# A change to a kernel

A Trainium2 kernel in raw Bass. Each change is traced through the code before it is run; then its result is given, and at the end why.

## The inputs

From the reference program:

~~~python
kernel_name = 'mk_dlrm_tower_d1_rec_r8_8c47dd'
~~~

The reference program's inputs, by name, type and shape:

~~~text
dense_ctx: float32 [2048, 16]
ids: int32 [2048, 32]
tbl_0: float32 [1000, 256]
tbl_1: float32 [1000, 256]
tbl_2: float32 [1250, 256]
tbl_3: float32 [1250, 256]
tbl_4: float32 [1000, 256]
tbl_5: float32 [1000, 256]
tbl_6: float32 [1000, 256]
tbl_7: float32 [1000, 256]
tbl_8: float32 [1000, 256]
tbl_9: float32 [12500, 256]
tbl_10: float32 [12500, 256]
tbl_11: float32 [1250, 256]
tbl_12: float32 [1250, 256]
tbl_13: float32 [1250, 256]
tbl_14: float32 [1250, 256]
tbl_15: float32 [1000, 256]
tbl_16: float32 [12500, 256]
tbl_17: float32 [1250, 256]
tbl_18: float32 [12500, 256]
tbl_19: float32 [1000, 256]
tbl_20: float32 [1000, 256]
tbl_21: float32 [1250, 256]
tbl_22: float32 [1000, 256]
tbl_23: float32 [1250, 256]
tbl_24: float32 [1000, 256]
tbl_25: float32 [12500, 256]
tbl_26: float32 [12500, 256]
tbl_27: float32 [1000, 256]
tbl_28: float32 [1250, 256]
tbl_29: float32 [12500, 256]
tbl_30: float32 [12500, 256]
tbl_31: float32 [1000, 256]
W_top1: float32 [512, 512]
b_top1: float32 [512]
W_top2: float32 [512, 256]
b_top2: float32 [256]
W_top3: float32 [256, 1]
~~~

## The kernel

This version passes the check below. Lines that stand in the diff are not repeated here, as marked.

~~~python
import concourse.bass as bass
from concourse import mybir
from contextlib import ExitStack
P = 128
D_HALVES = 2
# ... lines 6 to 16 stand in the diff
    first, side = 0, fields // 2
    while side:
        yield first, side
        first += fields // 2 * side
        side //= 2
def rows_of_w1(fields, features):
    order, rows = field_order(fields), []
    for _, side in squares(fields):
        for b in range(fields // 2 // side):
            for a in range(2 * b * side, (2 * b + 1) * side):
                for c in range((2 * b + 1) * side, (2 * b + 2) * side):
                    i, j = sorted((order[a], order[c]))
                    rows.append(i * (fields - 1) - i * (i - 1) // 2 + j - i - 1)
    return rows + list(range(len(rows), features))
def build(nc, dense_ctx, ids, ids_by_field, table_row_numbers, tables, w1, b1, w2, b2, w3, y):
    f32, i32, u32, f32r = mybir.dt.float32, mybir.dt.int32, mybir.dt.uint32, mybir.dt.float32r
    ALU, ACT = mybir.AluOpType, mybir.ActivationFunctionType
    batch, fields = ids.shape
    width = tables[0].shape[1]
    ctx_width = dense_ctx.shape[1]
    h1, h2 = w1.shape[1], w2.shape[1]
    pairs_of_fields = fields * (fields - 1) // 2
    features = pairs_of_fields + ctx_width
    tiles = batch // P
    groups = P // QUAD
    firsts = fields - 1
    bank_groups = 8
    fills = groups // bank_groups
# ... lines 45 to 75 stand in the diff
        def psum(name, shape):
            return ctx.enter_context(nc.psum_tensor(name, shape, f32))
# ... lines 78 to 104 stand in the diff
        gram_out = [gram_ps[k][:, 0:bank_groups * TILED * firsts].rearrange("p (g n) -> p g n", g=bank_groups)
                    for k in range(2)]
# ... lines 107 to 120 stand in the diff
        ident_filled = sem("ident_filled")
        ident_ready = sem("ident_ready")
        transposed = [sem(f"transposed{h}") for h in range(D_HALVES)]
        emb_copied = [sem(f"emb_copied{h}") for h in range(D_HALVES)]
        gram_done = [sem(f"gram_done{k}") for k in range(2)]
        dots_copied = [sem(f"dots_copied{k}") for k in range(2)]
        dots_spread = sem("dots_spread")
        packed_ready = [sem(f"packed_ready{k}") for k in range(2)]
        turned = [sem(f"turned{k}") for k in range(2)]
        feat_copied = [sem(f"feat_copied{k}") for k in range(2)]
        layer1_done = [sem(f"layer1_done{k}") for k in range(2)]
        hid1_copied = [sem(f"hid1_copied{k}") for k in range(2)]
        layer2_done = [sem(f"layer2_done{k}") for k in range(2)]
        hid2_copied = [sem(f"hid2_copied{k}") for k in range(2)]
        layer3_done = sem("layer3_done")
        y_copied = sem("y_copied")
        y_stored = sem("y_stored")
        def wait(eng, s, value):
            if value > 0:
                eng.wait_ge(s, value)
        block = ctx.enter_context(nc.Block())
        @block.sync
# ... lines 143 to 222 stand in the diff
                    wait(pe, y_copied, t)
                else:
                    wait(pe, hid2_copied[1], t)
                for g in range(bank_groups):
                    s = (fill * bank_groups + g) * QUAD
                    for h in range(D_HALVES):
                        for c in range(0, QUAD, TILED):
                            own = emb_t[u][:, h, s + c:s + c + TILED, :]
                            last = nc.tensor.matmul(gram_out[k][c * fields:(c + TILED) * fields, g, :],
                                                    own.rearrange("p s f -> p (s f)"), own[:, :, 0:firsts],
                                                    start=(h == 0), stop=(h == D_HALVES - 1))
                last.then_inc(gram_done[k], 1)
            def turn(t):
# ... lines 236 to 242 stand in the diff
                                               ident[:])
                    if j == k1 // 2 - 1:
                        last.then_inc(turned[k], 1)
            def layer1(t):
                for k in range(2):
                    pe.wait_ge(feat_copied[k], t + 1)
                for m in range(m1):
                    k, at = m * 2 // m1, (m % (m1 // 2)) * P
                    for i in range(k1):
                        last = nc.tensor.matmul(mlp_ps[k][:, at:at + P], w1_sb[:, i, m * P:(m + 1) * P],
                                                feat_t[:, i, :], start=(i == 0), stop=(i == k1 - 1))
                    if m % (m1 // 2) == m1 // 2 - 1:
                        last.then_inc(layer1_done[k], 1)
            def layer2(t):
                for k in range(2):
                    pe.wait_ge(hid1_copied[k], t + 1)
                for m in range(m2):
                    for i in range(m1):
                        last = nc.tensor.matmul(mlp_ps[m][:, 0:P], w2_sb[:, i, m * P:(m + 1) * P],
                                                hid1_t[:, i, :], start=(i == 0), stop=(i == m1 - 1))
                    last.then_inc(layer2_done[m], 1)
            def layer3(t):
# ... lines 265 to 323 stand in the diff
            fill = 2 * turn_of_bank + k
            eng.wait_ge(gram_done[k], t * fills_each + turn_of_bank + 1)
            for s in range(QUAD):
                own, at = slice(s * fields, (s + 1) * fields), s % TILED * firsts
                last = copy(dots[own, :, fill * bank_groups:(fill + 1) * bank_groups].rearrange("p f g -> p g f"),
# ... lines 329 to 334 stand in the diff
                    seen = dots_t[:].rearrange("p (b x) -> p b x", b=count)[:, :, 0:side * fields]
                    seen = seen.rearrange("p b (i j) -> p b i j", j=fields)[:, :, :, side:2 * side]
                    to = packed[:, first:first + count * side * side]
                    last = copy(to.rearrange("p (b i j) -> p b i j", b=count, j=side), seen)
            last.then_inc(packed_ready[who], 1)
        def turn_copy(eng, k, copy, t):
            eng.wait_ge(turned[k], t + 1)
            half = slice(k * k1 // 2, (k + 1) * k1 // 2)
            copy(feat_t[:, half, :], mlp_ps[k][:, 0:k1 // 2 * P].rearrange("p (k s) -> p k s", s=P)
                 ).then_inc(feat_copied[k], 1)
        def layer1_copy(eng, k, bias_relu, t):
            eng.wait_ge(layer1_done[k], t + 1)
            for j in range(m1 // 2):
                m = k * m1 // 2 + j
                last = bias_relu(hid1_t[:, m, :], mlp_ps[k][:, j * P:(j + 1) * P], b1_sb[:, m:m + 1])
# ... lines 350 to 355 stand in the diff
            copy = nc.vector.tensor_copy
            def bias_relu(out, x, bias):
                return nc.vector.tensor_scalar(out, x, bias, 0.0, ALU.add, ALU.max)
            def split_table(n):
                dve.wait_ge(tables_high, n + 1)
# ... lines 361 to 418 stand in the diff
            def bias_relu(out, x, bias):
                return nc.scalar.activation(out, x, ACT.Relu, bias=bias)
            def high_table(n):
# ... lines 422 to 460 stand in the diff
    from concourse.bass_utils import run_bass_kernel_spmd
    nc = bacc.Bacc("TRN2", target_bir_lowering=False, num_devices=1)
    arrays, aps = {}, {}
    for name, a in list(inputs.items()):
        a = np.ascontiguousarray(a)
        inputs[name] = a
    inputs["ids_by_field"] = np.ascontiguousarray(inputs["ids"].T)
    rows = inputs[f"tbl_{SELECTED[0]}"].shape[0] // SELECT_CHUNKS
    numbers = np.arange(rows * SELECT_CHUNKS, dtype=np.float32)
    inputs["table_row_numbers"] = numbers.reshape(rows, SELECT_CHUNKS)
    inputs["W_top1"] = inputs["W_top1"][rows_of_w1(inputs["ids"].shape[1], inputs["W_top1"].shape[0])]
    for name, a in inputs.items():
        arrays[f"in_{name}"] = a
        aps[name] = nc.dram_tensor(f"in_{name}", a.shape, mybir.dt.from_np(a.dtype), kind="ExternalInput").ap()
    batch, fields = inputs["ids"].shape
    y = nc.dram_tensor("out_y", (batch, 1), mybir.dt.float32, kind="ExternalOutput").ap()
    build(nc, aps["dense_ctx"], aps["ids"], aps["ids_by_field"], aps["table_row_numbers"],
          [aps[f"tbl_{f}"] for f in range(fields)],
          aps["W_top1"], aps["b_top1"], aps["W_top2"], aps["b_top2"], aps["W_top3"], y)
    r = run_bass_kernel_spmd(nc, [arrays], core_ids=[0])
    return r.results[0]["out_y"]
~~~

## The check

Each version is built for the chip and then run in the instruction-level simulator with its race detector on. The run must end, and the outputs must be finite and agree with the reference within bounds. A version can fail by a data race, a semaphore race, a deadlock, NaN or inf, wrong values, a read of memory that it has not written, or a refusal by the build. The simulator fills memory that was never written with NaN and refuses most reads of bytes that still belong to an earlier tile. The race detector takes semaphore waits and drains, with what follows from them, as order. Queue order serves between TensorE's matmuls and transposes, except in the row-tile case below; on another engine it does not order a compute instruction's write after an earlier compute instruction's read, whatever the distance. It also counts as data races, when nothing orders them, two engines on one PSUM bank and 32-partition quadrant, reads included; two matmuls from different row tiles of one tiling mode into one bank and quadrant; and two Pool instructions in which different Q7 cores both read or both write the same 16 partitions, the cores being counted from each operand's start partition. A wait on an engine's compute instruction covers its earlier compute instructions. Most reads of SBUF or PSUM bytes last written under another tensor's name are refused, padding included.

## Change 1, to the kernel above

~~~diff
--- before.py
+++ after.py
@@ -6,11 +6,13 @@
 QUAD = 4
 PAIR = 2
 DMA = 16
-SELECTED = (22, 24, 27, 31)
+SELECTED = (19, 20, 22, 24, 27, 31)
 SELECT_CHUNKS = 8
-RING = 8
+RING = 13
+SPRAY = 16
 TILED = 2
-SPRAY = 16
+EARLY = 2
+AHEAD = 4
 def field_order(fields):
     return [f for f in range(fields) if f not in SELECTED] + list(SELECTED)
 def squares(fields):
@@ -45,31 +47,42 @@
     fills_each = fills // 2
     k1, m1, m2 = features // P, h1 // P, h2 // P
     assert width == D_HALVES * P and features == k1 * P and fields == groups == P // QUAD
-    assert k1 == 4 and m1 == 4 and m2 == 2 and tiles % PAIR == 0 and fills_each == 2 and fills == QUAD
+    assert k1 == 4 and m1 == 4 and m2 == 2 and tiles % PAIR == 0 and fills == 4
     order = field_order(fields)
     n_sel = len(SELECTED)
+    n_rows = fields - n_sel
     pair_cols = PAIR * P
     select_rows = tables[SELECTED[0]].shape[0] // SELECT_CHUNKS
+    part = SELECT_CHUNKS // 2
     sprayed_rows = select_rows // SPRAY * SPRAY
     assert all(tables[f].shape[0] == SELECT_CHUNKS * select_rows for f in SELECTED) and select_rows <= P
-    def places(t, k):
-        end = fields if t < PAIR else fields - n_sel
-        return range(k * QUAD, min((k + 1) * QUAD, end))
-    def quads(t):
-        return fields // QUAD if t < PAIR else -(-(fields - n_sel) // QUAD)
-    quads_before = [sum(quads(i) for i in range(t)) for t in range(tiles + 1)]
-    every_quad = [(t, k) for t in range(tiles) for k in range(quads(t))]
+    quads = -(-n_rows // QUAD)
+    def places(k):
+        return range(k * QUAD, min((k + 1) * QUAD, n_rows))
+    every_quad = [(t, k) for t in range(tiles) for k in range(quads)]
+    def slots(g):
+        t, k = every_quad[g]
+        return [(t * n_rows + place) % RING for place in places(k)]
+    def quad_of_row(j):
+        t, place = divmod(j, n_rows)
+        return t * quads + place // QUAD
     def rows_landed(g):
-        return sum(len(places(*every_quad[i])) for i in range(g % RING, g + 1, RING))
-    early = n_sel // 2
+        return sum(len(places(every_quad[i][1])) for i in range(g % 4, g + 1, 4))
     def jobs(t):
-        p, at = (t + 1) // PAIR, range(0, early) if t % PAIR else range(early, n_sel)
-        return [(p, i) for i in at] if 1 <= p < tiles // PAIR else []
+        p, at = (t + 1) // PAIR, range(0, EARLY) if t % PAIR else range(EARLY, n_sel)
+        if t == 0:
+            at = range(0, n_sel)
+        return [(p, i) for i in at] if p < tiles // PAIR else []
     def job_number(p, i):
-        return (p - 1) * n_sel + i
-    n_jobs = (tiles // PAIR - 1) * n_sel
+        return p * n_sel + i
     def jobs_in_bank(bank, p):
-        return len(range(bank, p * n_sel, 2))
+        return len(range(bank, (p + 1) * n_sel, 2))
+    turns_at_start = quads + AHEAD
+    turns_odd, turns_even = 6, 8
+    def quad_turned(t, at):
+        pairs_before, odd = divmod(t - 1, PAIR)
+        g = turns_at_start + pairs_before * (turns_odd + turns_even) + odd * turns_odd + at
+        return g if g < len(every_quad) else None
     with ExitStack() as ctx:
         def sbuf(name, shape, dt=f32):
             return ctx.enter_context(nc.sbuf_tensor(name, shape, dt))
@@ -78,27 +91,29 @@
         def sem(name):
             return ctx.enter_context(nc.semaphore(name))
         ids_sb = sbuf("ids_sb", [P, tiles, fields], i32)
-        rows = [sbuf(f"rows{r}", [P, QUAD, width]) for r in range(RING)]
+        rows = sbuf("rows", [P, RING, width])
         emb_t = [sbuf(f"emb_t{u}", [P, D_HALVES, P, fields]) for u in range(PAIR)]
-        dots = sbuf("dots", [P, firsts, groups])
+        dots_sb = sbuf("dots", [P, firsts * groups])
+        dots = dots_sb[:].rearrange("p (f g) -> p f g", g=groups)
+        packed = dots_sb[:, 0:features]
         dots_t = sbuf("dots_t", [P, (fields + 1) * fields])
-        packed = sbuf("packed", [P, features])
-        feat_t = sbuf("feat_t", [P, k1, P])
-        hid1_t = sbuf("hid1_t", [P, m1, P])
+        feat_t = dots_t[:, 0:k1 * P].rearrange("p (k s) -> p k s", s=P)
+        hid1_t = dots_t[:, k1 * P:(k1 + m1) * P].rearrange("p (k s) -> p k s", s=P)
         hid2_t = sbuf("hid2_t", [P, m2, P])
-        y_sb = sbuf("y_sb", [P, PAIR])
+        y_sb = hid2_t[0:1, 0, :]
+        ctx_sb = sbuf("ctx_sb", [P, tiles, ctx_width])
         w1_sb = sbuf("w1_sb", [P, k1, h1])
         w2_sb = sbuf("w2_sb", [P, m1, h2])
         w3_sb = sbuf("w3_sb", [P, m2])
         b1_sb = sbuf("b1_sb", [P, m1])
         b2_sb = sbuf("b2_sb", [P, m2])
         ident = sbuf("ident", [P, P])
-        sel_raw = emb_t[1][0:select_rows].rearrange("p h s f -> p (h s f)")[
-            :, 0:n_sel * SELECT_CHUNKS * width].rearrange("p (n x) -> p n x", n=n_sel)
         sel_high = sbuf("sel_high", [select_rows, n_sel, SELECT_CHUNKS, width], f32r)
+        sel_at = -(-nc.sbuf_base // 32) * 32
         sel_low = sbuf("sel_low", [select_rows, n_sel, SELECT_CHUNKS, width], f32r)
+        sel_raw = nc.alloc_sbuf_tensor_at("sel_raw", [select_rows, n_sel, SELECT_CHUNKS * width], f32, offset=sel_at)
         sel_ids = [sbuf(f"sel_ids{s}", [P, pair_cols], i32) for s in range(2)]
-        onehot = [sbuf(f"onehot{s}", [select_rows, SELECT_CHUNKS, pair_cols], f32r) for s in range(2)]
+        onehot = sbuf("onehot", [select_rows, SELECT_CHUNKS, pair_cols], f32r)
         row_numbers = sbuf("row_numbers", [select_rows, SELECT_CHUNKS])
         tr_ps = [[psum(f"tr_ps{h}{b}", [P, QUAD, P]) for b in range(2)] for h in range(D_HALVES)]
         gram_ps = [psum(f"gram_ps{k}", [P, QUAD * P]) for k in range(2)]
@@ -107,14 +122,14 @@
         mlp_ps = gram_ps
         sel_ps = [psum(f"sel_ps{b}", [P, D_HALVES, pair_cols]) for b in range(2)]
         ids_loaded = [sem(f"ids_loaded{i}") for i in range(2)]
-        rows_loaded = [sem(f"rows_loaded{r}") for r in range(RING)]
+        rows_loaded = [sem(f"rows_loaded{r}") for r in range(4)]
         tables_loaded = [sem(f"tables_loaded{n}") for n in range(n_sel)]
         numbers_loaded = sem("numbers_loaded")
         tables_high = sem("tables_high")
         tables_split = sem("tables_split")
         sel_ids_loaded = [sem(f"sel_ids_loaded{s}") for s in range(2)]
-        onehot_built = sem("onehot_built")
-        selected = sem("selected")
+        onehot_built = [sem(f"onehot_built{s}") for s in range(2)]
+        half_selected = [sem(f"half_selected{s}") for s in range(2)]
         sel_copied = [[sem(f"sel_copied{b}{u}") for u in range(PAIR)] for b in range(2)]
         weights_loaded = sem("weights_loaded")
         ctx_loaded = sem("ctx_loaded")
@@ -143,80 +158,80 @@
         def _(sp):
             def load_sel_ids(p, i):
                 j = job_number(p, i)
-                wait(sp, onehot_built, j - 1)
+                wait(sp, onehot_built[1], j - 1)
                 f = SELECTED[i]
                 sp.dma_start(sel_ids[j % 2][:], ids_by_field[f:f + 1, p * pair_cols:(p + 1) * pair_cols]
                              .to_broadcast([P, pair_cols])).then_inc(sel_ids_loaded[j % 2], DMA)
-            def load_ctx(t):
-                wait(sp, turned[1], t)
-                sp.dma_start(packed[:, pairs_of_fields:], dense_ctx[t * P:(t + 1) * P, :]).then_inc(ctx_loaded, DMA)
-            def store_y(p):
-                sp.wait_ge(y_copied, (p + 1) * PAIR)
-                with nc.allow_non_contiguous_dma(reason="the results, a word per sample"):
-                    sp.dma_start(y[p * pair_cols:(p + 1) * pair_cols, :].rearrange("(u p) o -> p (u o)", p=P),
-                                 y_sb[:]).then_inc(y_stored, DMA)
+            def load_table(n):
+                table = tables[SELECTED[n]].rearrange("(p c) w -> p (c w)", c=SELECT_CHUNKS)
+                sp.dma_start(sel_raw[0:sprayed_rows, n, :], table[0:sprayed_rows, :]).then_inc(tables_loaded[n], DMA)
+                sp.dma_start(sel_raw[sprayed_rows:select_rows, n, :], table[sprayed_rows:select_rows, :]
+                             ).then_inc(tables_loaded[n], DMA)
             sp.dma_start(ids_sb[:, 0, :], ids[0:P, :]).then_inc(ids_loaded[0], DMA)
             sp.dma_start(ids_sb[:, 1:tiles, :], ids[P:batch, :].rearrange("(t p) f -> p t f", p=P)
                          ).then_inc(ids_loaded[1], DMA)
             sp.dma_start(row_numbers[:], table_row_numbers).then_inc(numbers_loaded, DMA)
-            for n, f in enumerate(SELECTED):
-                table = tables[f].rearrange("(p c) w -> p (c w)", c=SELECT_CHUNKS)
-                sp.dma_start(sel_raw[0:sprayed_rows, n, :], table[0:sprayed_rows, :]).then_inc(tables_loaded[n], DMA)
-                sp.dma_start(sel_raw[sprayed_rows:select_rows, n, :], table[sprayed_rows:select_rows, :]
-                             ).then_inc(tables_loaded[n], DMA)
-            for job in jobs(1):
+            for job in jobs(0)[:2]:
                 load_sel_ids(*job)
+            load_table(0)
+            for n in range(1, n_sel):
+                sp.wait_ge(rows_loaded[(n - 1) % 4], rows_landed(n - 1) * DMA)
+                load_table(n)
             sp.dma_start(w1_sb[:], w1.rearrange("(k p) n -> p k n", p=P)).then_inc(weights_loaded, DMA)
             sp.dma_start(w2_sb[:], w2.rearrange("(k p) n -> p k n", p=P)).then_inc(weights_loaded, DMA)
+            sp.dma_start(ctx_sb[:], dense_ctx.rearrange("(t p) n -> p t n", p=P)).then_inc(ctx_loaded, DMA)
+            for job in jobs(0)[2:4]:
+                load_sel_ids(*job)
             with nc.allow_non_contiguous_dma(reason="columns of a few hundred words, once"):
                 sp.dma_start(w3_sb[:], w3.rearrange("(k p) o -> p (k o)", p=P)).then_inc(weights_loaded, DMA)
                 sp.dma_start(b1_sb[:], b1.rearrange("(k p) -> p k", p=P)).then_inc(weights_loaded, DMA)
                 sp.dma_start(b2_sb[:], b2.rearrange("(k p) -> p k", p=P)).then_inc(weights_loaded, DMA)
-            load_ctx(0)
+            for job in jobs(0)[4:]:
+                load_sel_ids(*job)
             for t in range(1, tiles + 1):
-                for job in jobs(t + 1):
+                for job in jobs(t):
                     load_sel_ids(*job)
-                if t < tiles:
-                    load_ctx(t)
-                if t % PAIR == 0:
-                    store_y(t // PAIR - 1)
-            sp.wait_ge(y_stored, DMA * (tiles // PAIR))
+                sp.wait_ge(y_copied, t)
+                sp.dma_start(y[(t - 1) * P:t * P, :].rearrange("s o -> o s"), y_sb).then_inc(y_stored, DMA)
+            sp.wait_ge(y_stored, DMA * tiles)
         @block.gpsimd
         def _(pool):
             nc.gpsimd.memset(ident[:], 1.0).then_inc(ident_filled, 1)
             pool.wait_ge(ident_filled, 1)
             nc.gpsimd.affine_select(out=ident[:], in_=ident[:], compare_op=ALU.is_equal, fill=0.0, base=0,
                                     pattern=[[-1, P]], channel_multiplier=1).then_inc(ident_ready, 1)
+            freed = 0
             for g, (t, k) in enumerate(every_quad):
                 if k == 0 and t < 2:
                     pool.wait_ge(ids_loaded[t], DMA)
-                wait(pool, transposed[1], g - RING + 1)
-                for j, place in enumerate(places(t, k)):
+                for slot, place in zip(slots(g), places(k)):
+                    j = t * n_rows + place - RING
+                    if j >= 0 and quad_of_row(j) >= freed:
+                        freed = quad_of_row(j) + 1
+                        pool.wait_ge(transposed[1], freed)
                     f = order[place]
                     pool.indirect_dma_start(
-                        out=rows[g % RING][:, j, :], out_offset=None, in_=tables[f],
+                        out=rows[:, slot, :], out_offset=None, in_=tables[f],
                         in_offset=bass.IndirectOffsetOnAxis(ap=ids_sb[:, t, f:f + 1].bitcast(u32), axis=0),
-                    ).then_inc(rows_loaded[g % RING], DMA)
+                    ).then_inc(rows_loaded[g % 4], DMA)
         @block.tensor
         def _(pe):
-            def transpose(t, k):
-                if k >= quads(t):
+            def transpose(g, h):
+                if g is None:
                     return
-                g = quads_before[t] + k
-                pe.wait_ge(rows_loaded[g % RING], rows_landed(g) * DMA)
-                for h in range(D_HALVES):
-                    wait(pe, emb_copied[h], g - 1)
-                    for j in range(len(places(t, k))):
-                        last = nc.tensor.transpose(tr_ps[h][g % 2][:, j, :], rows[g % RING][:, j, h * P:(h + 1) * P],
-                                                   ident[:])
-                    last.then_inc(transposed[h], 1)
+                if h == 0:
+                    pe.wait_ge(rows_loaded[g % 4], rows_landed(g) * DMA)
+                wait(pe, emb_copied[h], g - 1)
+                for j, slot in enumerate(slots(g)):
+                    last = nc.tensor.transpose(tr_ps[h][g % 2][:, j, :], rows[:, slot, h * P:(h + 1) * P], ident[:])
+                last.then_inc(transposed[h], 1)
             def gram(t, fill):
                 u, k, turn_of_bank = t % PAIR, fill % 2, fill // 2
                 if fill == 0:
                     for h in range(D_HALVES):
-                        pe.wait_ge(emb_copied[h], quads_before[t + 1])
+                        pe.wait_ge(emb_copied[h], (t + 1) * quads)
                     for b in range(2):
-                        wait(pe, sel_copied[b][u], jobs_in_bank(b, t // PAIR))
+                        pe.wait_ge(sel_copied[b][u], jobs_in_bank(b, t // PAIR))
                 if turn_of_bank:
                     pe.wait_ge(dots_copied[k], t * fills_each + turn_of_bank)
                 elif k == 0:
@@ -236,7 +251,6 @@
                 for k in range(2):
                     pe.wait_ge(dots_copied[k], (t + 1) * fills_each)
                     pe.wait_ge(packed_ready[k], t + 1)
-                pe.wait_ge(ctx_loaded, (t + 1) * DMA)
                 for i in range(k1):
                     k, j = i * 2 // k1, i % (k1 // 2)
                     last = nc.tensor.transpose(mlp_ps[k][:, j * P:(j + 1) * P], packed[:, i * P:(i + 1) * P],
@@ -265,59 +279,108 @@
                 for k in range(2):
                     pe.wait_ge(hid2_copied[k], t + 1)
                 for i in range(m2):
-                    last = nc.tensor.matmul(mlp_ps[0][:, 0:1], hid2_t[:, i, :], w3_sb[:, i:i + 1],
+                    last = nc.tensor.matmul(mlp_ps[0][0:1, 0:P], w3_sb[:, i:i + 1], hid2_t[:, i, :],
                                             start=(i == 0), stop=(i == m2 - 1))
                 last.then_inc(layer3_done, 1)
-            def select(p, i):
+            def select(job, h):
+                if job is None:
+                    return
+                p, i = job
                 j = job_number(p, i)
-                if j == 0:
-                    pe.wait_ge(tables_split, n_sel)
-                pe.wait_ge(onehot_built, j + 1)
-                for u in range(PAIR):
-                    wait(pe, sel_copied[j % 2][u], j // 2)
-                for h in range(D_HALVES):
-                    for c in range(SELECT_CHUNKS):
+                if h == 0:
+                    if p == 0:
+                        pe.wait_ge(tables_split, i + 1)
+                    for u in range(PAIR):
+                        wait(pe, sel_copied[j % 2][u], j // 2)
+                for half in range(2):
+                    if h == 0:
+                        pe.wait_ge(onehot_built[half], j + 1)
+                    for c in range(half * part, (half + 1) * part):
                         for table in (sel_high, sel_low):
                             last = nc.tensor.matmul(sel_ps[j % 2][:, h, :], table[:, i, c, h * P:(h + 1) * P],
-                                                    onehot[j % 2][:, c, :], start=(c == 0 and table is sel_high),
+                                                    onehot[:, c, :], start=(c == 0 and table is sel_high),
                                                     stop=(c == SELECT_CHUNKS - 1 and table is sel_low))
-                last.then_inc(selected, 1)
-            def period(t):
-                turning = (lambda k: transpose(t, k)) if t < tiles else (lambda k: None)
-                now = jobs(t)
-                for fill in range(fills):
-                    turning(fill)
-                    gram(t - 1, fill)
-                turning(4)
-                for job in now[:1]:
-                    select(*job)
+                    if h == 1:
+                        last.then_inc(half_selected[half], 1)
+            def odd_period(t):
+                early = (jobs(t) + [None] * EARLY)[:EARLY]
+                def turning(at):
+                    for h in range(D_HALVES):
+                        transpose(quad_turned(t, at), h)
+                gram(t - 1, 0)
+                select(early[0], 0)
+                turning(0)
+                gram(t - 1, 1)
+                select(early[0], 1)
+                turning(1)
+                gram(t - 1, 2)
+                gram(t - 1, 3)
+                turning(2)
+                for h in range(D_HALVES):
+                    select(early[1], h)
                 turn(t - 1)
-                turning(5)
+                turning(3)
                 if t == 1:
                     pe.wait_ge(weights_loaded, 5 * DMA)
                 layer1(t - 1)
+                turning(4)
+                layer2(t - 1)
+                transpose(quad_turned(t, 5), 0)
+                layer3(t - 1)
+                transpose(quad_turned(t, 5), 1)
+            def even_period(t):
+                late = (jobs(t) + [None] * 4)[:4]
+                def turning(at):
+                    for h in range(D_HALVES):
+                        transpose(quad_turned(t, at), h)
+                gram(t - 1, 0)
+                gram(t - 1, 1)
+                turning(0)
+                gram(t - 1, 2)
+                gram(t - 1, 3)
+                turning(1)
+                for h in range(D_HALVES):
+                    select(late[0], h)
+                turn(t - 1)
+                turning(2)
+                layer1(t - 1)
+                turning(3)
+                layer2(t - 1)
+                select(late[1], 0)
+                layer3(t - 1)
+                select(late[1], 1)
+                turning(4)
+                for h in range(D_HALVES):
+                    select(late[2], h)
+                turning(5)
+                select(late[3], 0)
                 turning(6)
-                layer2(t - 1)
+                select(late[3], 1)
                 turning(7)
-                for job in now[1:]:
-                    select(*job)
-                layer3(t - 1)
             pe.wait_ge(ident_ready, 1)
-            for k in range(quads(0)):
-                transpose(0, k)
-            for t in range(1, tiles + 1):
-                period(t)
-        def emb_copy(eng, h, copy, t, k):
-            if t >= tiles or k >= quads(t):
+            first_jobs = jobs(0)
+            for g in range(turns_at_start):
+                for h in range(D_HALVES):
+                    transpose(g, h)
+                for job in first_jobs[g - 2:g - 1] if g >= 2 else []:
+                    for h in range(D_HALVES):
+                        select(job, h)
+            for t in range(1, tiles + 1, PAIR):
+                odd_period(t)
+                even_period(t + 1)
+        def emb_copy(eng, h, copy, g):
+            if g is None:
                 return
-            g, at = quads_before[t] + k, places(t, k)
+            (t, k) = every_quad[g]
+            at = places(k)
             eng.wait_ge(transposed[h], g + 1)
             copy(emb_t[t % PAIR][:, h, :, at[0]:at[-1] + 1].rearrange("p (g s) f -> p f s g", s=QUAD),
                  tr_ps[h][g % 2][:, 0:len(at), :].rearrange("p f (s g) -> p f s g", s=QUAD)
                  ).then_inc(emb_copied[h], 1)
-        def sel_copy(copy, p, i, u):
+        def sel_copy(copy, job, u):
+            p, i = job
             j = job_number(p, i)
-            copy(emb_t[u][:, :, :, fields - n_sel + i].rearrange("p h (g s) -> p h s g", s=QUAD),
+            copy(emb_t[u][:, :, :, n_rows + i].rearrange("p h (g s) -> p h s g", s=QUAD),
                  sel_ps[j % 2][:, :, u * P:(u + 1) * P].rearrange("p h (s g) -> p h s g", s=QUAD)
                  ).then_inc(sel_copied[j % 2][u], 1)
         def dots_copy(eng, k, copy, t, turn_of_bank):
@@ -329,6 +392,8 @@
                             gram_out[k][own, :, at:at + firsts])
             last.then_inc(dots_copied[k], 1)
         def pack_copy(who, copy, t):
+            if who == 0:
+                copy(packed[:, pairs_of_fields:], ctx_sb[:, t, :])
             for first, side in squares(fields):
                 if (side == fields // 2) == (who == 1):
                     count = fields // 2 // side
@@ -350,6 +415,8 @@
             last.then_inc(hid1_copied[k], 1)
         def layer2_copy(eng, k, bias_relu, t):
             eng.wait_ge(layer2_done[k], t + 1)
+            if k == 0:
+                wait(eng, y_stored, t * DMA)
             bias_relu(hid2_t[:, k, :], mlp_ps[k][:, 0:P], b2_sb[:, k:k + 1]).then_inc(hid2_copied[k], 1)
         @block.vector
         def _(dve):
@@ -361,58 +428,102 @@
                 nc.vector.tensor_tensor(sel_low[:, n].rearrange("p c w -> p (c w)"), sel_raw[:, n, :],
                                         sel_high[:, n].rearrange("p c w -> p (c w)").bitcast(f32), ALU.subtract
                                         ).then_inc(tables_split, 1)
-            def build_onehot(p, i, half):
-                j = job_number(p, i)
+            def build_onehot(job, half):
+                if job is None:
+                    return
+                j = job_number(*job)
                 if half == 0:
                     if j == 0:
                         dve.wait_ge(numbers_loaded, DMA)
                     dve.wait_ge(sel_ids_loaded[j % 2], (j // 2 + 1) * DMA)
-                    wait(dve, selected, j - 1)
-                part = SELECT_CHUNKS // 2
-                for c in range(half * part, (half + 1) * part):
-                    last = nc.vector.tensor_scalar(onehot[j % 2][:, c, :], sel_ids[j % 2][0:select_rows, :],
-                                                   row_numbers[:, c:c + 1], None, ALU.is_equal)
-                if half == 1:
-                    last.then_inc(onehot_built, 1)
+                wait(dve, half_selected[half], j)
+                for c in range(part):
+                    at = half * part + c
+                    last = nc.vector.tensor_scalar(onehot[:, at, :], sel_ids[j % 2][0:select_rows, :],
+                                                   row_numbers[:, at:at + 1], None, ALU.is_equal)
+                last.then_inc(onehot_built[half], 1)
             def spread(t):
                 for k in range(2):
                     dve.wait_ge(dots_copied[k], (t + 1) * fills_each)
-                nc.vector.transpose(dots_t[:, 0:firsts * fields], dots[:].rearrange("p f g -> p (f g)")
-                                    ).then_inc(dots_spread, 1)
-            def period(t):
-                halves = [(job, half) for job in jobs(t) for half in range(2)]
-                for k in range(fills):
-                    emb_copy(dve, 0, copy, t, k)
-                    if k % 2 == 0:
-                        dots_copy(dve, 0, copy, t - 1, k // 2)
-                    for job, half in halves[k:k + 1]:
-                        build_onehot(*job, half)
-                if t % PAIR == 0:
-                    for p, i in jobs(t - 1):
-                        dve.wait_ge(gram_done[1], t * fills_each)
-                        sel_copy(copy, p, i, 1)
-                emb_copy(dve, 0, copy, t, 4)
-                spread(t - 1)
-                dve.wait_ge(dots_spread, t)
-                pack_copy(0, copy, t - 1)
+                nc.vector.transpose(dots_t[:, 0:firsts * fields], dots_sb[:]).then_inc(dots_spread, 1)
+            def y_copy(t):
+                dve.wait_ge(layer3_done, t + 1)
+                copy(y_sb, mlp_ps[0][0:1, 0:P]).then_inc(y_copied, 1)
+            def turn_dots(t):
+                spread(t)
+                dve.wait_ge(dots_spread, t + 1)
+                pack_copy(0, copy, t)
+            def odd_period(t):
+                early = (jobs(t) + [None] * EARLY)[:EARLY]
+                next_late = (jobs(t + 1) + [None])[0]
+                def emb(at):
+                    emb_copy(dve, 0, copy, quad_turned(t, at))
+                dots_copy(dve, 0, copy, t - 1, 0)
+                emb(0)
+                build_onehot(early[1], 0)
+                build_onehot(early[1], 1)
+                emb(1)
+                dots_copy(dve, 0, copy, t - 1, 1)
+                emb(2)
+                turn_dots(t - 1)
                 turn_copy(dve, 0, copy, t - 1)
-                emb_copy(dve, 0, copy, t, 5)
+                emb(3)
                 layer1_copy(dve, 0, bias_relu, t - 1)
-                emb_copy(dve, 0, copy, t, 6)
+                build_onehot(next_late, 0)
+                emb(4)
                 layer2_copy(dve, 0, bias_relu, t - 1)
-                emb_copy(dve, 0, copy, t, 7)
-                dve.wait_ge(layer3_done, t)
-                if t % PAIR == 1:
-                    wait(dve, y_stored, (t - 1) // PAIR * DMA)
-                copy(y_sb[:, (t - 1) % PAIR:(t - 1) % PAIR + 1], mlp_ps[0][:, 0:1]).then_inc(y_copied, 1)
-            for k in range(quads(0)):
-                emb_copy(dve, 0, copy, 0, k)
-                if k >= 4 and k - 4 < n_sel:
-                    split_table(k - 4)
-            for t in range(1, tiles + 1):
-                if t == 1:
-                    dve.wait_ge(weights_loaded, 5 * DMA)
-                period(t)
+                build_onehot(next_late, 1)
+                emb(5)
+                y_copy(t - 1)
+            def even_period(t):
+                late = (jobs(t) + [None] * 4)[:4]
+                next_early = (jobs(t + 1) + [None])[0]
+                def emb(at):
+                    emb_copy(dve, 0, copy, quad_turned(t, at))
+                after = [late[i + 1] if late[i + 1:] and late[i + 1] else next_early if late[i] else None
+                         for i in range(4)]
+                dots_copy(dve, 0, copy, t - 1, 0)
+                emb(0)
+                dots_copy(dve, 0, copy, t - 1, 1)
+                for job in jobs(t - 1):
+                    dve.wait_ge(gram_done[1], t * fills_each)
+                    sel_copy(copy, job, 1)
+                emb(1)
+                turn_dots(t - 1)
+                turn_copy(dve, 0, copy, t - 1)
+                emb(2)
+                build_onehot(after[0], 0)
+                layer1_copy(dve, 0, bias_relu, t - 1)
+                build_onehot(after[0], 1)
+                emb(3)
+                layer2_copy(dve, 0, bias_relu, t - 1)
+                y_copy(t - 1)
+                build_onehot(after[1], 0)
+                build_onehot(after[1], 1)
+                emb(4)
+                build_onehot(after[2], 0)
+                build_onehot(after[2], 1)
+                emb(5)
+                emb(6)
+                build_onehot(after[3], 0)
+                build_onehot(after[3], 1)
+                emb(7)
+            first_jobs = jobs(0)
+            for half in range(2):
+                build_onehot(first_jobs[0], half)
+            next_jobs = first_jobs[1:] + jobs(1)[:1]
+            for g in range(turns_at_start):
+                emb_copy(dve, 0, copy, g)
+                if 1 <= g <= n_sel:
+                    split_table(g - 1)
+                for job in next_jobs[g - 2:g - 1] if g >= 2 else []:
+                    for half in range(2):
+                        build_onehot(job, half)
+            dve.wait_ge(weights_loaded, 5 * DMA)
+            dve.wait_ge(ctx_loaded, DMA)
+            for t in range(1, tiles + 1, PAIR):
+                odd_period(t)
+                even_period(t + 1)
         @block.scalar
         def _(act):
             copy = nc.scalar.copy
@@ -422,39 +533,66 @@
                 act.wait_ge(tables_loaded[n], 2 * DMA)
                 copy(sel_high[:, n].rearrange("p c w -> p (c w)"), sel_raw[:, n, :]).then_inc(tables_high, 1)
             def copy_selected(t, job):
-                act.wait_ge(selected, job_number(*job) + 1)
+                if job is None:
+                    return
+                act.wait_ge(half_selected[1], job_number(*job) + 1)
                 for u in range(1 if t % PAIR else PAIR):
-                    sel_copy(copy, *job, u)
-            def period(t):
-                now = jobs(t)
-                for k in range(fills):
-                    emb_copy(act, 1, copy, t, k)
-                    if k == 0 and t == 1:
-                        act.wait_ge(tables_split, n_sel)
-                    if k % 2 == 1:
-                        dots_copy(act, 1, copy, t - 1, k // 2)
-                emb_copy(act, 1, copy, t, 4)
-                act.wait_ge(dots_spread, t)
-                pack_copy(1, copy, t - 1)
+                    sel_copy(copy, job, u)
+            def turn_dots(t):
+                act.wait_ge(dots_spread, t + 1)
+                pack_copy(1, copy, t)
+            def odd_period(t):
+                early = (jobs(t) + [None] * EARLY)[:EARLY]
+                def emb(at):
+                    emb_copy(act, 1, copy, quad_turned(t, at))
+                emb(0)
+                dots_copy(act, 1, copy, t - 1, 0)
+                emb(1)
+                dots_copy(act, 1, copy, t - 1, 1)
+                emb(2)
+                if early[0]:
+                    act.wait_ge(gram_done[0], t * fills_each)
+                copy_selected(t, early[0])
+                turn_dots(t - 1)
                 turn_copy(act, 1, copy, t - 1)
-                emb_copy(act, 1, copy, t, 5)
-                for job in now[:1]:
-                    copy_selected(t, job)
+                copy_selected(t, early[1])
+                emb(3)
                 layer1_copy(act, 1, bias_relu, t - 1)
-                emb_copy(act, 1, copy, t, 6)
+                emb(4)
                 layer2_copy(act, 1, bias_relu, t - 1)
-                emb_copy(act, 1, copy, t, 7)
-                for job in now[1:]:
-                    copy_selected(t, job)
-            for k in range(quads(0)):
-                emb_copy(act, 1, copy, 0, k)
-                if k >= 3 and k - 3 < n_sel:
-                    high_table(k - 3)
-            act.wait_ge(tables_split, n_sel)
-            for t in range(1, tiles + 1):
-                if t == 1:
-                    act.wait_ge(weights_loaded, 5 * DMA)
-                period(t)
+                emb(5)
+            def even_period(t):
+                late = (jobs(t) + [None] * 4)[:4]
+                def emb(at):
+                    emb_copy(act, 1, copy, quad_turned(t, at))
+                dots_copy(act, 1, copy, t - 1, 0)
+                emb(0)
+                dots_copy(act, 1, copy, t - 1, 1)
+                emb(1)
+                turn_dots(t - 1)
+                turn_copy(act, 1, copy, t - 1)
+                copy_selected(t, late[0])
+                emb(2)
+                layer1_copy(act, 1, bias_relu, t - 1)
+                emb(3)
+                layer2_copy(act, 1, bias_relu, t - 1)
+                copy_selected(t, late[1])
+                emb(4)
+                emb(5)
+                copy_selected(t, late[2])
+                emb(6)
+                copy_selected(t, late[3])
+                emb(7)
+            for g in range(turns_at_start):
+                if g < n_sel:
+                    high_table(g)
+                emb_copy(act, 1, copy, g)
+                if 2 <= g < 2 + n_sel:
+                    copy_selected(0, jobs(0)[g - 2])
+            act.wait_ge(weights_loaded, 5 * DMA)
+            for t in range(1, tiles + 1, PAIR):
+                odd_period(t)
+                even_period(t + 1)
 def kernel(**inputs):
     import numpy as np
     import concourse.bacc as bacc
~~~

### Trace

1. The hunks, in order.
 - Constants: `SELECTED` grows to six fields, `RING = 13` now counts row slots, and `EARLY` and `AHEAD` are new.
 - Index helpers: 26 row fields, 7 quads per tile, `jobs`, `job_number`, `quad_turned`.
 - SBUF: one `rows` tensor; `packed` inside `dots_sb`; `feat_t` and `hid1_t` inside `dots_t`; `y_sb` inside `hid2_t`; `sel_raw` placed at the address of `sel_low`; one `onehot`.
 - Semaphores: four `rows_loaded`, `onehot_built[2]`, `half_selected[2]`.
 - SP: order of loads, `jobs(t)` in the loop, a y store per tile.
 - Pool: waits per row slot.
 - PE: split `select`, odd and even periods, a turned-round `layer3`.
 - DVE and ACT: the matching periods.

2. Numbers. `fields` = 32, `n_sel` = 6, `n_rows` = 26, `quads` = 7, width 256. `turns_at_start` = 11. In period 1 `quad_turned` gives 11..16, in period 2 17..24, in period 3 25..30. The last odd period starts at 7·tiles−3, so exactly three turns remain.

3. Space, in bytes per partition: rows 13312, emb_t 65536, dots 3968, dots_t 4224, hid2 1024, w1 8192 (h1 = 512), w2 4096, ident 512, sel_high and sel_low 98304, sel_ids 2048, onehot 8192, and four small tensors padded to 128. The sum is 209536, plus 192 per tile for ids and ctx. The old sum is 210592 plus 128 per tile. Against about 212,800, both hold up to 17 tiles. The tile count is 2048 // 128 = 16. At 16 tiles the new version needs 212608, less than the old 212640.

4. Can `sel_raw` over `sel_low` spoil a table? Chunk n is loaded under `sel_raw`, ACT reads it in `high_table(n)`, and DVE waits on `tables_high` ≥ n+1, reads `sel_raw[:, n]` and writes `sel_low[:, n]` at the same elements. Other n are disjoint, and PE reads under `sel_low` after `tables_split` ≥ i+1. That holds, provided the base helper yields the address that `sel_low` gets; its code is not printed.

5. Do `packed`, `feat_t` and `hid1_t` overwrite live data? `pack_copy` runs after `dots_spread`, hence after the transpose has read `dots_sb`. `turn_copy` waits on `turned[k]`, and `turn` waited on both `packed_ready`, so both engines have finished reading `dots_t`. The next `dots_copy` and `spread` follow `gram_done`, which PE reaches after `turn`, `layer1` and `layer2`. These are ordered.

6. `y_sb` is partition 0 of `hid2_t[:, 0]`. `y_copy` waits on `layer3_done`; the next `layer2_copy` with k == 0 does `wait(eng, y_stored, t * DMA)`. `layer3` now has a [128, 1] stationary and a [128, 128] moving operand, output [1, 128]. Shapes and reuse agree.

7. Can two quads' DMAs blur a `rows_loaded` wait? Quad g+4 shares the semaphore. Quad 4 follows `transposed[1]` ≥ 1, set at place 13 (j = 0). Quad 5 begins with j = 7, quad 1. Quad 9 begins with row 21, quad 5; quad 10 with row 25, quad 6. Each earlier quad had landed before the shared semaphore moves again.

8. Is `emb_t` overwritten while `gram` reads it? Tile 2 starts with quad 14, period 1's `turning(3)`, after `gram(0, 3)`. Tile 3 starts with quad 21, period 2's `turning(4)`, after `gram(1, 3)`. The early ACT copy waits on `gram_done[0]` only, which does not cover fill 3, but the same engine's `dots_copy(act, 1, copy, t - 1, 1)` already waited on `gram_done[1]` ≥ 2t. DVE's u = 1 copies wait on `gram_done[1]` explicitly.

9. Start-up order of the selections. At turn g DVE builds job g−1, needing `half_selected` ≥ g−1; PE selects job g−2 at turn g, with its onehot and split made at DVE's turn g−1 (job 0's onehot earlier still). SP loads jobs 0 and 1, the tables, jobs 2 and 3, then 4 and 5. Job 5's load waits for `onehot_built[1]` ≥ 4, which job 3's build at g = 4 supplies. Job 6 is built at g = 7 and its ids come from SP's t = 1 iteration, before any y wait. The start-up moves.

10. Now `sel_ids` in the steady loop. The old SP ran `for job in jobs(t + 1)`; the new one runs `for job in jobs(t)` and then `sp.wait_ge(y_copied, t)`. For at least four tiles, `jobs(1)` = jobs 6 and 7 and `jobs(2)` = jobs 8 to 11. So SP at t = 1 loads 6 and 7, waits for `y_copied` ≥ 1, stores, and only in iteration t = 2 issues job 8's load.

11. Does DVE want job 8 earlier than that? In `odd_period(1)`, `next_late = (jobs(t + 1) + [None])[0]` is job (1, 2), number 1·6+2 = 8. After `layer1_copy` comes `build_onehot(next_late, 0)`, whose half 0 does `dve.wait_ge(sel_ids_loaded[j % 2], (j // 2 + 1) * DMA)`: semaphore 0 at 5·16 = 80. Loads issued on semaphore 0 so far are jobs 0, 2, 4 and 6, so it stands at 64.

12. Can `y_copied` reach 1 by another path? Its only increment is in `y_copy`, on DVE, called as the last line of `odd_period`, after this build. DVE stops before it. Even `layer2_copy(dve, 0, ...)` comes after the stalled build, so `layer3` on PE never gets `hid2_copied[0]`. SP waits for DVE's `y_copied`, DVE waits for SP's job 8 ids. No other queue loads `sel_ids`. The circle is closed on every schedule, whatever the DMA timing.

13. Would a two-tile batch escape? There `jobs(1)` and `jobs(2)` are empty because `p < tiles // PAIR` fails, so `next_late` is None. With `ids` [2048, 32] and `tiles = batch // P` there are 16 tiles.

14. The remaining even-period needs, briefly: jobs 9 to 11 are loaded in SP's t = 2 iteration before `y_copied` ≥ 2, and job 12 is built after `y_copy(1)`. Only the odd period's `next_late` precedes its own release.

15. Weighing. Aliases, row ring, PSUM banks and operand shapes close; the space sum and the placed tensor leave a small doubt about the build. The cycle between SP's `wait_ge(y_copied, 1)` and DVE's wait for 80 on `sel_ids_loaded[0]` is certain with four or more tiles, and no race was found ahead of it. The forecast is a deadlock in the first odd period.

Verdict before the run: it deadlocks (chance of passing: 4 in 100).

### Result

The version deadlocked.

~~~text
DeadlockException: Deadlock detected!
simulate(): machine quiescent with 17 timeline(s) still parked — deadlock:
  core 0 I-2205: parked on SemWait { wait: SyncWait { sync_type: semaphore, id: 150, ant_name: Some("hid2_copied0"), wait_mode: sem_ge_imm, wait_value: Some(1), wait_reg: None }, receive_overhead_ns: 12 }
  core 0 I-450: parked on SemWait { wait: SyncWait { sync_type: semaphore, id: 130, ant_name: Some("transposed1"), wait_mode: sem_ge_imm, wait_value: Some(17), wait_reg: None }, receive_overhead_ns: 8 }
  core 0 I-7440: parked on SemWait { wait: SyncWait { sync_type: semaphore, id: 115, ant_name: Some("sel_ids_loaded0"), wait_mode: sem_ge_imm, wait_value: Some(80), wait_reg: None }, receive_overhead_ns: 11 }
  core 0 I-8630: parked on SemWait { wait: SyncWait { sync_type: semaphore, id: 130, ant_name: Some("transposed1"), wait_mode: sem_ge_imm, wait_value: Some(17), wait_reg: None }, receive_overhead_ns: 8 }
[cut]
~~~

## Trying a fix

Steps 10 to 12 found it: `sel_ids_loaded0` short of 80 is DVE's wait for job 8, and `hid2_copied0` short of 1 is PE's `layer3(0)`. SP must issue job 8 before `y_copied` ≥ 1; loading one period ahead in SP supplies that. The message is cut.

~~~diff
--- before.py
+++ after.py
@@ -187,8 +187,8 @@
                 sp.dma_start(b1_sb[:], b1.rearrange("(k p) -> p k", p=P)).then_inc(weights_loaded, DMA)
                 sp.dma_start(b2_sb[:], b2.rearrange("(k p) -> p k", p=P)).then_inc(weights_loaded, DMA)
-            for job in jobs(0)[4:]:
+            for job in jobs(0)[4:] + jobs(1):
                 load_sel_ids(*job)
             for t in range(1, tiles + 1):
-                for job in jobs(t):
+                for job in jobs(t + 1):
                     load_sel_ids(*job)
                 sp.wait_ge(y_copied, t)
~~~

Job 8 needs `onehot_built[1]` ≥ 7, supplied at start-up. The new risk is a store held behind loads: job 11 needs count 10, but job 9's second half is built before `layer2_copy` waits on `y_stored`. Jobs 12 and 13 wait on jobs 10 and 11, which need no later store. No space changes. Races in periods the deadlock hid are the remaining doubt. Chance of passing: 88 in 100.

The patched version passed the check.

The simulator run confirms that the cycle is gone and that the check finds no second fault behind it; it was not run on a chip. The patch cures the fault but adds more order than needed. At t = 1 the first y store also stands behind job 11's load, hence job 9's build in the even period. By steps 11 and 14 only job 8 had to go ahead of the y wait.

## Why change 1 failed

A load must not stand behind a wait whose producer stands behind that load's consumer: the two queues then wait for each other, whatever the timing. The earlier passing kernel kept this by running `jobs(t + 1)` ahead of the y wait of the same iteration. A chip would hang too (not run): the Trainium skill, "Debugging Trainium Hangs", names unsatisfiable semaphore waits as a cause.

The trace in hindsight. The forecast was right, and steps 10 to 12 decided it.

Step 13's two-tile case does not arise: the message's wait for job 8 agrees that `jobs(2)` is not empty. Steps 3 and 4 rested on the tile count of 16 and on the unprinted base helper. The failing version was built, which settles the space, and its run went past the table splits with no complaint about `sel_raw`. The patched version changes no SBUF line and passed, so the placement and the reuse in steps 5, 6 and 8 stood the check in the later periods too.

To carry over. When a load queue is re-timed, or a consumer is moved a period earlier, count for each kind of period, the first included, what the load semaphore holds at the consumer's wait, and check that the loader is not itself waiting on something that is produced only after that wait, on the consumer's queue or on one that depends on it.
